# A change to a kernel

A Trainium2 kernel in raw Bass. Each change is traced through the code before it is run; then its result is given, and at the end why.

## The inputs

The reference program's inputs, by name, type and shape:

~~~text
x: float32 [32, 32, 256]
ctx_768: float32 [32, 257, 192]
L0_xattn_Wq: float32 [256, 1024]
L0_xattn_Wk: float32 [192, 1024]
L0_xattn_Wv: float32 [192, 1024]
L0_xattn_Wo: float32 [1024, 256]
L0_xattn_bo: float32 [256]
L0_attn_W_qkv: float32 [256, 768]
L0_attn_b_qkv: float32 [768]
L0_attn_W_out: float32 [256, 256]
L0_attn_b_out: float32 [256]
L0_attn_rel_bias: float32 [513, 16]
L0_ffn_w_gate: float32 [704, 256]
L0_ffn_w_up: float32 [704, 256]
L0_ffn_w_down: float32 [256, 704]
L1_xattn_Wq: float32 [256, 256]
L1_xattn_bq: float32 [256]
L1_xattn_Wk: float32 [192, 256]
L1_xattn_bk: float32 [256]
L1_xattn_Wv: float32 [192, 256]
L1_xattn_bv: float32 [256]
L1_xattn_Wo: float32 [256, 256]
L1_xattn_bo: float32 [256]
L1_attn_Wq: float32 [256, 256]
L1_attn_Wk: float32 [256, 256]
L1_attn_Wv: float32 [256, 256]
L1_attn_gamma: float32 [1]
L1_ffn_W: float32 [256, 256]
L1_ffn_b: float32 [256]
L1_ffn_V_r: float32 [256, 32]
L1_ffn_C: float32 [256, 32]
L2_xattn_w_q: float32 [256, 1024]
L2_xattn_w_k: float32 [192, 1024]
L2_xattn_w_v: float32 [192, 1024]
L2_xattn_w_o: float32 [1024, 256]
L2_xattn_b_o: float32 [256]
L2_attn_key_w: float32 [256, 256]
L2_attn_key_b: float32 [256]
L2_attn_vq_w: float32 [512, 256]
L2_attn_out_w: float32 [256, 256]
L2_attn_out_b: float32 [256]
L2_ffn_gate_w: float32 [256, 8]
L2_ffn_gate_b: float32 [8]
L2_ffn_w1: float32 [8, 256, 1024]
L2_ffn_b1: float32 [8, 1024]
L2_ffn_w2: float32 [8, 1024, 256]
L2_ffn_b2: float32 [8, 256]
L3_xattn_ln1_g: float32 [256]
L3_xattn_ln1_b: float32 [256]
L3_xattn_ln2_g: float32 [192]
L3_xattn_ln2_b: float32 [192]
L3_xattn_Wq: float32 [256, 256]
L3_xattn_bq: float32 [256]
L3_xattn_Wk: float32 [192, 256]
L3_xattn_bk: float32 [256]
L3_xattn_Wv: float32 [192, 256]
L3_xattn_bv: float32 [256]
L3_xattn_Wo: float32 [256, 256]
L3_xattn_bo: float32 [256]
L3_attn_Wq: float32 [256, 256]
L3_attn_bq: float32 [256]
L3_attn_Wk: float32 [256, 256]
L3_attn_bk: float32 [256]
L3_attn_Wv: float32 [256, 256]
L3_attn_bv: float32 [256]
L3_attn_Wo: float32 [256, 256]
L3_attn_bo: float32 [256]
L3_ffn_Wg: float32 [256, 8]
L3_ffn_bg: float32 [8]
L3_ffn_W1: float32 [8, 256, 1024]
L3_ffn_b1: float32 [8, 1024]
L3_ffn_W2: float32 [8, 1024, 256]
L3_ffn_b2: float32 [8, 256]
~~~

## The kernel

This version passes the check below. Parts that the changes do not touch are left out, as marked.

~~~python
from contextlib import ExitStack
import numpy as np
import concourse.bass as bass
from concourse import mybir
ALU = mybir.AluOpType
ACT = mybir.ActivationFunctionType
F32 = mybir.dt.float32
F32R = mybir.dt.float32r
U32 = mybir.dt.uint32
BF16 = mybir.dt.bfloat16
AX = mybir.AxisListType
P = 128
BATCH, SEQ, D = 32, 32, 256
TOKENS = BATCH * SEQ
TILES = TOKENS // P
PER_TILE = P // SEQ
CD = D // P
HALF = 512
EPS = 1e-5
class Core:
    def __init__(self, nc, ctx, dram):
        self.nc, self.dram = nc, dram
        self.x = ctx.enter_context(nc.sbuf_tensor("x", [P, TILES, D], F32))
        self.xn = ctx.enter_context(nc.sbuf_tensor("xn", [P, TILES, D], F32))
        self.xnT = ctx.enter_context(nc.sbuf_tensor("xnT", [P, CD, TOKENS], F32))
        self.ident = ctx.enter_context(nc.sbuf_tensor("ident", [P, P], F32))
        self.neghalf = ctx.enter_context(nc.sbuf_tensor("neghalf", [P, TILES], F32))
        KV, CTX = dram["ctx_768"].shape[1:]
        self.partsT = nc.dram_tensor("ctx_partsT", (BATCH, P, 2, 2, KV + 1), F32, kind="Internal").ap()
        self.partsN = nc.dram_tensor("ctx_partsN", (BATCH, P, 2, 3 * P), F32, kind="Internal").ap()
        self.bank = [ctx.enter_context(nc.psum_tensor(f"bank{i}", [P, 512], F32)) for i in range(8)]
class Stage:
    def __init__(self, core, ctx, name):
        self.core, self.ctx, self.name, self.sems = core, ctx, name, []
        ctx.callback(self.end)
# ... lines 36 to 38 left out
    def sb(self, name, shape, dt=F32):
        return self.ctx.enter_context(self.core.nc.sbuf_tensor(f"{self.name}_{name}", shape, dt))
    def sem(self, name):
        self.sems.append(self.core.nc.alloc_semaphore(f"{self.name}_{name}"))
        return self.sems[-1]
class Chain:
    def __init__(self, eng, sem, start=0):
        self.eng, self.sem, self.n, self.start = eng, sem, 0, start
    def __call__(self, instruction):
        self.n += 1
        instruction.then_inc(self.sem, 1)
# ... lines 50 to 58 stand in the diff
        self.rstd = st.sb("ln_rstd", [P, TILES])
        self.stats_done = st.sem("ln_stats_done")
        self.mv_ready = st.sem("ln_mv_ready")
# ... lines 62 to 71 stand in the diff
            for t in half:
                dve.wait_ge(self.stats_done, t + 1)
                nc.vector.bn_aggr(self.mv[:, t, :], self.stats[:, t, :]).then_inc(self.mv_ready, 1)
        if meanwhile:
            meanwhile()
        for h, half in enumerate(self.HALVES):
            dve.wait_ge(self.rstd_ready, h + 1)
            for t in half:
                nc.vector.tensor_scalar(xn[:, t, :], x[:, t, :], self.mv[:, t, 0:1], self.rstd[:, t:t + 1],
# ... lines 81 to 86 stand in the diff
            if self.twice:
                veps = nc.gpsimd.tensor_scalar(self.veps[:, of], self.mv[:, of, 1], 1.0 + EPS, EPS * EPS, ALU.mult, ALU.add)
            else:
                veps = nc.gpsimd.tensor_scalar(self.veps[:, of], self.mv[:, of, 1], EPS, None, ALU.add)
            veps.then_inc(self.veps_done, 1)
            pool.wait_ge(self.veps_done, h + 1)
            nc.gpsimd.tensor_tensor(self.rstd[:, of], self.veps[:, of], self.core.neghalf[:, of],
                                    ALU.pow).then_inc(self.rstd_ready, 1)
# ... lines 95 to 101 stand in the diff
            if t % 4 == 3:
                last.then_inc(self.turned, 1)
    def act(self, act, group=None):
        core = self.core
        for g in range(TILES // 4) if group is None else [group]:
            act.wait_ge(self.turned, g + 1)
# ... lines 108 to 119 stand in the diff
        cT = st.sb("cT", [R, D])
# ... lines 121 to 124 left out
        w_ready = st.sem("w_ready")
# ... lines 126 to 131 stand in the diff
            sp.dma_start(vT[:, :], d["L1_ffn_V_r_T"]).then_inc(loaded, 16)
# ... lines 133 to 135 left out
        @block.gpsimd
# ... lines 137 to 145 stand in the diff
            for c in range(CD):
# ... lines 147 to 149 left out
            for t in range(TILES):
                if t % 4 == 0:
                    pe.wait_ge(ln.xnT_ready, CD * (t // 4 + 1))
                if t >= 4:
                    pe.wait_ge(x_done, t - 3)
                y = core.bank[4 + t % 4][:, 0:D]
                tok = slice(t * P, (t + 1) * P)
# ... lines 157 to 163 left out
        def _(dve):
# ... lines 165 to 171 left out
            for t in range(TILES):
                dve.wait_ge(y_done, t + 1)
# ... lines 174 to 179 stand in the diff
        self.core = core
        self.COLS = core.dram["L0_ffn_w"].shape[1]
        self.N = self.COLS // self.PIECES
        self.BLOCKS = self.N // Fp4.BLOCK
        self.kept = core.nc.dram_tensor("fp4_w_quantised", (P, self.COLS), F32, kind="Internal").ap()
        self.loaded = ctx.enter_context(core.nc.semaphore("fp4_w_loaded"))
# ... lines 186 to 189 left out
    def piece(self, i):
        return slice(i * self.N, (i + 1) * self.N)
    def slot(self, i):
        return 5 + 2 * i
class ContextNorm:
    def __init__(self, core, ctx):
        nc = core.nc
        self.core, self.KV = core, core.dram["ctx_768"].shape[1]
        self.KCH = self.KV // P
        assert self.KV == self.KCH * P + 1
        self.BLOCKS = BATCH * self.KCH
        self.stat = ctx.enter_context(nc.sbuf_tensor("ctx_stat", [P, 3, self.KCH, BATCH], F32))
        self.ends = nc.dram_tensor("ctx_ends", (BATCH, 3), F32, kind="Internal").ap()
        self.rows = nc.dram_tensor("ctx_rows", (3, BATCH, self.KV), F32, kind="Internal").ap()
def stage_wide_attention(core, name, wq, wk, wv, wo, bo, first, cn=None, qw=None):
    nc, d = core.nc, core.dram
    HEADS, GROUP, HD = 16, 4, 64
    KV, CTX = d["ctx_768"].shape[1:]
# ... lines 208 to 213 left out
    GROUPS = HEADS // GROUP
    UNITS = PER_TILE * GROUPS
    ALL = TILES * UNITS
# ... lines 217 to 219 left out
    PIECES = 4
    FOLD = (4, 10, 12, 14)
# ... lines 222 to 230 stand in the diff
        wk_s = st.sb("wk", [P, QCH, 2 * P])
        wv1, wv2 = st.sb("wv1", [P, INNER]), st.sb("wv2", [P, INNER])
        if first:
# ... lines 234 to 238 left out
        last = st.sb("last", [P, 2, BATCH])
# ... lines 240 to 249 left out
        if cn:
            KCH = cn.KCH
            raw = st.sb("raw", [P, PER_TILE, KCH, CTX])
            stats, mv = st.sb("stats", [P, 2, KCH, 6]), st.sb("mv", [P, KCH, BATCH, 2])
            veps, half = st.sb("veps", [P, KCH, BATCH]), st.sb("half", [P, 2, KCH])
# ... lines 255 to 260 left out
            stats_done, mv_ready = st.sem("stats_done"), st.sem("mv_ready")
# ... lines 262 to 277 left out
        if first:
# ... lines 279 to 286 left out
        turned = st.sem("turned")
# ... lines 288 to 293 stand in the diff
        block = ctx.enter_context(nc.Block())
# ... lines 295 to 304 left out
        def unit_of(n):
            return n // UNITS, n % UNITS // GROUPS, n % GROUPS
        def T_ready(eng, j, b):
            if first:
                eng.wait_ge(ctx_split, (j * PER_TILE + b) * PIECES + 2)
            else:
                eng.wait_ge(T_loaded[b], (j + 1) * 16)
        def N_ready(eng, j, b):
            if first:
                eng.wait_ge(ctx_split, (j * PER_TILE + b + 1) * PIECES)
# ... lines 315 to 398 left out
        def _(pool):
# ... lines 400 to 402 left out
            def split(n, piece):
# ... lines 404 to 407 left out
                if piece == 0:
                    pool.wait_ge(T_loaded[b], (i + 1) * 48)
                    if i:
                        pool.wait_ge(oT_ready, (i - 1) * UNITS + (b + 1) * GROUPS)
                        pool.wait_ge(ctx_kept[b], i * 32)
                    done = nc.gpsimd.tensor_scalar(hi, raw, 1.0, None, ALU.mult)
                elif piece == 1:
                    pool.wait_ge(ctx_split, n * PIECES + 1)
                    done = nc.gpsimd.tensor_tensor(lo, raw, hi, ALU.subtract)
                elif piece == 2:
                    pool.wait_ge(N_loaded[b], (i + 1) * 32)
                    nc.gpsimd.tensor_tensor(rows, rows, last_row[:, n % 2:n % 2 + 1, :].broadcast_to([P, 2, CTX]), ALU.subtract).then_inc(ctx_moved, 1)
                    pool.wait_ge(ctx_moved, n + 1)
                    done = nc.gpsimd.tensor_scalar(row_hi, rows, 1.0, None, ALU.mult)
                else:
                    pool.wait_ge(ctx_split, n * PIECES + 3)
                    nc.gpsimd.tensor_tensor(second_lo, rows[:, :, P:CTX], row_hi[:, :, P:CTX], ALU.subtract)
                    done = nc.gpsimd.tensor_tensor(first_lo, rows[:, :, 0:P], row_hi[:, :, 0:P], ALU.subtract)
                done.then_inc(ctx_split, 1)
# ... lines 427 to 429 left out
            if first:
                pads()
# ... lines 432 to 440 stand in the diff
            else:
# ... lines 442 to 448 left out
                nc.gpsimd.tensor_scalar(veps_last[:, :], mv_last[:, 1:2], EPS, None, ALU.add).then_inc(veps_last_ready, 1)
                pool.wait_ge(veps_last_ready, 1)
                for k in range(2):
                    nc.gpsimd.tensor_tensor(stat_last[:, 1 + k:2 + k], veps_last[:, :], half[0:BATCH, k, 0:1], ALU.pow).then_inc(stat_last_ready, 1)
                for n in range(BATCH):
                    pool.wait_ge(mv_ready, (n + 1) * KCH)
                    nc.gpsimd.tensor_copy(cn.stat[:, 0, :, n], mv[:, :, n, 0]).then_inc(stat_ready, 1)
                    nc.gpsimd.tensor_scalar(veps[:, :, n], mv[:, :, n, 1], EPS, None, ALU.add).then_inc(veps_ready, 1)
# ... lines 457 to 462 stand in the diff
                bank, filled = [(M0, m0_filled), (M1, m1_filled)][m]
# ... lines 464 to 611 left out
            def normalise(n):
                act.wait_ge(rsum_ready, n + 1)
                nc.scalar.mul(probs[:, n % RING, :], probs[:, n % RING, :], rsum[:, n % RING:n % RING + 1]).then_inc(norm_ready, 1)
# ... lines 615 to 660 left out
        def _(dve):
# ... lines 662 to 700 left out
            def moments(n):
                dve.wait_ge(stats_done, (n + 1) * KCH)
                for c in range(KCH):
                    nc.vector.bn_aggr(mv[:, c, n, :], stats[:, n % 2, c, :]).then_inc(mv_ready, 1)
# ... lines 705 to 751 left out
            for t in range(ALL + UNITS):
                j, s = divmod(t, UNITS)
                ahead, behind = j + 1 < TILES, j > 0
                if ahead and s - 1 in FOLD:
# ... lines 756 to 760 left out
                if ahead and s - 1 in FOLD:
# ... lines 762 to 766 left out
                if ahead and s == 3:
                    queries(j + 1)
                if t == UNITS - 1:
# ... lines 770 to 775 stand in the diff
                        quantise(i, o)
                if cn and t < ALL:
                    n, c = divmod(t, GROUPS)
                    if c < KCH:
                        statistics(n, c)
                    elif c == KCH:
# ... lines 782 to 787 stand in the diff
    KV, CTX = d["ctx_768"].shape[1:]
# ... lines 789 to 794 left out
    GROUPS = HEADS // GROUP
    UNITS = PER_TILE * GROUPS
    ALL = TILES * UNITS
# ... lines 798 to 800 left out
    VALUES, TAKE, PROJECT, ADD = (6, 8), (7, 9), 10, 11
# ... lines 802 to 808 stand in the diff
        wk_s = st.sb("wk", [P, 2, D])
# ... lines 810 to 816 left out
        last = st.sb("last", [P, 2, BATCH])
# ... lines 818 to 841 left out
        turned = st.sem("turned")
        probsT_hi_ready, probsT_ready = st.sem("probsT_hi_ready"), st.sem("probsT_ready")
        pv_done, oT_ready = st.sem("pv_done"), st.sem("oT_ready")
# ... lines 845 to 850 stand in the diff
        def key_step(t):
            return (t // GROUPS + 1, t % GROUPS // 2) if t % 2 == 0 and t // GROUPS + 1 < BATCH else None
# ... lines 853 to 885 left out
        def _(pool):
# ... lines 887 to 898 left out
            def normalise(n):
                pool.wait_ge(rsum_ready, n + 1)
                nc.gpsimd.tensor_scalar(probs[:, n % RING, :], probs[:, n % RING, :], rsum[:, n % RING:n % RING + 1], None, ALU.mult).then_inc(norm_ready, 1)
# ... lines 902 to 906 left out
            for t in range(ALL + NORM):
                j, s = divmod(t, UNITS)
                if NORM <= t:
                    normalise(t - NORM)
# ... lines 911 to 918 left out
                if 0 < j < TILES and s < BLOCKS_AT:
                    spread(j, UNITS - BLOCKS_AT + s)
# ... lines 921 to 928 stand in the diff
                pe.wait_ge(wq_loaded, 32)
# ... lines 930 to 936 left out
            def keys(n, c):
                b, of = n % PER_TILE, slice(c * P, (c + 1) * P)
# ... lines 939 to 1097 left out
        def _(dve):
# ... lines 1099 to 1116 left out
            def probsT_lo(n):
                dve.wait_ge(probsT_hi_ready, n + 1)
                hi, lo = [x[:, n // 2 % PAIRS, :, n % 2, :] for x in probsT]
                nc.vector.tensor_tensor(lo, TB[n % 2][:, 0:2 * P].rearrange("p (c n) -> p c n", c=2), hi, ALU.subtract).then_inc(probsT_ready, 1)
            def add(j):
                dve.wait_ge(m2_filled, j * 3 + 3)
                nc.vector.tensor_tensor(core.x[:, j, :], core.x[:, j, :], M2[:, 0:D], ALU.add).then_inc(x_done, 1)
# ... lines 1124 to 1128 left out
            for t in range(ALL + UNITS):
                j, s = divmod(t, UNITS)
# ... lines 1131 to 1138 left out
                if t == UNITS - 1:
# ... lines 1140 to 1145 stand in the diff
                         d["L0_xattn_bo"], True, qw=qw)
# ... lines 1147 to 1154 left out
def stage_attn0(core, qw):
    nc, d = core.nc, core.dram
    HEADS, HD = 16, 16
    HPC = P // HD
    SCALE = HD ** -0.5
    PAIR = 2
    RING = 4
# ... lines 1162 to 1168 stand in the diff
        bo = st.sb("bo", [P, D])
# ... lines 1170 to 1199 left out
        x_done = st.sem("x_done")
# ... lines 1201 to 1205 left out
        def spread_keys(eng, t, c):
# ... lines 1207 to 1209 left out
            return eng.tensor_tensor(k_heads[:, t % 2, c], k.broadcast_to(full), m.broadcast_to(full), ALU.mult)
# ... lines 1211 to 1220 left out
        def _(pool):
            ln.pool(pool)
# ... lines 1223 to 1229 stand in the diff
                if s < TILES:
# ... lines 1231 to 1235 left out
                if SOFT <= s < TILES + SOFT:
# ... lines 1237 to 1241 left out
                    nc.gpsimd.tensor_tensor(s_sub[:, z], s_rel[:, z], s_max[:, z].unsqueeze(2).broadcast_to([P, HEADS, SEQ]),
                                            ALU.subtract).then_inc(sub_ready, 1)
# ... lines 1244 to 1304 left out
        def _(act):
# ... lines 1306 to 1308 left out
            for t in range(TILES):
                act.wait_ge(v_done, t + 1)
                of = bank[6 + t % 2][:, 0:D].rearrange("p (g i e) -> p i g e", i=PAIR, e=HD)
                for i in range(PAIR):
                    done = nc.scalar.copy(v[:, t, i:HEADS:PAIR, i * HD:(i + 1) * HD], of[:, i])
                done.then_inc(v_ready, 1)
            for s in range(SOFT, TILES + TURN):
# ... lines 1316 to 1321 left out
                if s >= TURN:
# ... lines 1323 to 1326 left out
                    for c in range(CD):
                        done = nc.scalar.activation(oT[:, t % 2, c, :], bank[2 + t % 2][:, c * P:(c + 1) * P], ACT.Identity,
# ... lines 1329 to 1331 left out
        def _(dve):
# ... lines 1333 to 1344 left out
            for s in range(TILES + ADD):
# ... lines 1346 to 1366 left out
                if TURN <= s < TILES + TURN:
# ... lines 1368 to 1371 left out
                    for b in range(PER_TILE):
                        r = slice(b * SEQ, (b + 1) * SEQ)
                        last = nc.vector.transpose(probsT[r, t % 2, :, r], probs[r, t % RING])
                    last.then_inc(probsT_ready, 1)
                if s >= ADD:
                    t = s - ADD
                    dve.wait_ge(y_done, t + 1)
                    nc.vector.tensor_tensor(core.x[:, t, :], core.x[:, t, :], bank[6 + t % 2][:, 0:D], ALU.add).then_inc(x_done, 1)
def stage_one_head(core, name, wq, wk, wv, wo, b_qkv, bo, gamma, ew=None):
    nc, d = core.nc, core.dram
# ... lines 1382 to 1388 stand in the diff
        v = core.xn if soft_theta else st.sb("v", [P, TILES, D])
# ... lines 1390 to 1404 left out
        x_done = st.sem("x_done")
        steps = st.sem("dve_steps")
        if soft_theta:
# ... lines 1408 to 1414 left out
        else:
# ... lines 1416 to 1421 stand in the diff
        @block.sync
        def _(sp):
            for n, m in enumerate([wq, wk, wv]):
                sp.dma_start(w[:, :, n * D:(n + 1) * D], m.rearrange("(c p) n -> p c n", p=P)).then_inc(loaded, 16)
            if soft_theta:
# ... lines 1427 to 1433 left out
        @block.gpsimd
# ... lines 1435 to 1447 stand in the diff
            pe.wait_ge(loaded, 16 * LOADS)
            for n in range(2):
                pe.wait_ge(ln.xnT_ready, CD * (n + 1))
# ... lines 1451 to 1499 left out
        def _(act):
# ... lines 1501 to 1511 left out
            if soft_theta:
                for t in range(TILES):
# ... lines 1514 to 1516 left out
                    for c in range(CD):
                        done = nc.scalar.activation(oT[:, t % 2, c, :], bank[4 + t % 2][:, c * P:(c + 1) * P], ACT.Identity,
# ... lines 1519 to 1521 left out
        def _(dve):
# ... lines 1523 to 1544 left out
            nc.vector.tensor_tensor(sub[:, :, :], logits, smax[:, :].unsqueeze(2).broadcast_to([P, TILES, SEQ]),
                                    ALU.subtract).then_inc(sub_ready, 1)
            dve.wait_ge(probs_ready, 1)
            dve.wait_ge(probsT_zero, 1)
            for b in range(PER_TILE):
                r = slice(b * SEQ, (b + 1) * SEQ)
# ... lines 1551 to 1554 left out
            if not soft_theta:
                step(nc.vector.tensor_scalar(rgamma[:, :], rsum[:, :], gamma_s[:, 0:1], None, ALU.mult))
                dve.wait_ge(x_plus_ready, 1)
                for t in range(TILES):
# ... lines 1559 to 1564 stand in the diff
                if s < TILES:
# ... lines 1566 to 1570 left out
                if s >= 2:
                    t = s - 2
                    dve.wait_ge(y_done, t + 1)
                    nc.vector.tensor_tensor(core.x[:, t, :], core.x[:, t, :], bank[6 + t % 2][:, 0:D], ALU.add).then_inc(x_done, 1)
# ... lines 1575 to 1581 left out
class Fp4:
# ... lines 1583 to 1586 left out
    def __init__(self, st, n):
        self.nc, blocks = st.core.nc, n // self.BLOCK
        self.amax, self.rscale = st.sb("fp4_amax", [P, blocks]), st.sb("fp4_rscale", [P, blocks])
        self.scale = st.sb("fp4_scale", [P, 2, blocks])
        self.mag, self.top = st.sb("fp4_mag", [P, n]), st.sb("fp4_top", [P, n])
        self.q = st.sb("fp4_q", [P, 2, n], BF16)
        self.mag_ready, self.q_ready = st.sem("fp4_mag_ready"), st.sem("fp4_q_ready")
        self.q_signed, self.done = st.sem("fp4_q_signed"), st.sem("fp4_done")
# ... lines 1595 to 1621 left out
def stage_fp4_ffn(core, qw):
# ... lines 1623 to 1632 left out
    with ExitStack() as ctx:
        st = Stage(core, ctx, "fp4")
        ln = Norm(st)
# ... lines 1636 to 1644 left out
        turned, turned_ready = st.sem("turned"), st.sem("turned_ready")
        gate_done, up_done, silu_ready, h_ready = st.sem("gate_done"), st.sem("up_done"), st.sem("silu_ready"), st.sem("h_ready")
        h_turned, hT_ready = st.sem("h_turned"), st.sem("hT_ready")
        y_done, x_done = st.sem("y_done"), st.sem("x_done")
# ... lines 1649 to 1653 left out
        chunk = lambda k: core.xn[:, 2 * k:2 * k + 2, :].rearrange("p t n -> p (t n)")
# ... lines 1655 to 1660 left out
        for k in range(FCH):
# ... lines 1662 to 1667 stand in the diff
            def quantise_x(k):
# ... lines 1669 to 1676 left out
            quantise_h(0)
# ... lines 1678 to 1683 stand in the diff
                pe.wait_ge(fp4.done, X_AT[k] + 1)
                if k:
                    pe.wait_ge(turned_ready, WJOBS + k)
                for c in range(CD):
                    for z in range(2):
                        mm = nc.tensor.transpose(XT[:, (c * 2 + z) * P:(c * 2 + z + 1) * P], core.xn[:, 2 * k + z, c * P:(c + 1) * P], core.ident[:, :])
                mm.then_inc(turned, 1)
# ... lines 1691 to 1789 left out
        def _(dve):
# ... lines 1791 to 1801 left out
            def add(t):
                dve.wait_ge(y_done, t + 1)
                nc.vector.tensor_tensor(core.x[:, t, :], core.x[:, t, :], Y[t % 2][:, 0:D], ALU.add).then_inc(x_done, 1)
            ln.dve(dve)
            dve.wait_ge(ln.xn_ready, TILES)
            for k in range(AHEAD):
                quantise_x(k)
            for s in range(TILES + 2):
# ... lines 1810 to 1812 left out
                if s == 0:
# ... lines 1814 to 1819 stand in the diff
    HALVES = CD * 2
# ... lines 1821 to 1826 left out
    LAG = 3
# ... lines 1828 to 1834 stand in the diff
        bo = st.sb("bo", [P, D])
# ... lines 1836 to 1860 left out
        y_done, x_done = st.sem("y_done"), st.sem("x_done")
# ... lines 1862 to 1882 left out
        def _(pool):
            for a in (decay, vT, dv):
# ... lines 1885 to 1891 stand in the diff
            for i in range(HALVES):
# ... lines 1893 to 1900 left out
        def _(pe):
            ln.pe(pe)
            pe.wait_ge(loaded, 16 * 8)
            for r, (kind, n, c) in enumerate(PROJ):
                if c == 0 and kind == "v":
                    pe.wait_ge(ln.xnT_ready, CD * (n + 1))
# ... lines 1907 to 2026 left out
    def __init__(self, st, experts, wg, bg, logits):
        self.core, self.E, self.wg_dram, self.bg_dram, self.logits = st.core, experts, wg, bg, logits
        full = [P, TILES, experts]
        self.wg, self.bg = st.sb("gate_w", [P, CD, experts]), st.sb("gate_b", [P, experts])
        self.number = st.sb("gate_number", [P, experts])
        self.sub, self.probs, self.mask = st.sb("gate_sub", full), st.sb("gate_probs", full), st.sb("gate_mask", full)
        self.second, self.weight = st.sb("gate_second", full), st.sb("gate_weight", full)
        self.most, self.total = st.sb("gate_most", [P, TILES]), st.sb("gate_total", [P, TILES])
        self.top, self.index = st.sb("gate_top", [P, TILES, 8]), st.sb("gate_index", [P, TILES, 8], U32)
        self.place = st.sb("gate_place", [P, TILES, 8])
        self.loaded = st.sem("gate_loaded")
        self.logits_done, self.sub_ready = st.sem("gate_logits_done"), st.sem("gate_sub_ready")
        self.exp_ready, self.ready = st.sem("gate_exp_ready"), st.sem("gate_ready")
# ... lines 2040 to 2044 left out
        core, nc = self.core, self.core.nc
# ... lines 2046 to 2084 left out
    def __init__(self, core, ctx, outer):
        nc, d = core.nc, core.dram
        self.core, self.d = core, d
        self.E, _, self.FF = d["L2_ffn_w1"].shape
        self.FCH = self.FF // P
        self.CAPACITY = int(1.25 * TOKENS / self.E)
        self.SLOTS = self.E * self.CAPACITY
        self.w1 = [ctx.enter_context(nc.sbuf_tensor("moecap_w1_early", [P, self.EARLY, CD, self.FF], F32))]
        self.w2 = [ctx.enter_context(nc.sbuf_tensor("moecap_w2_early", [P, self.EARLY, self.FCH, D], F32))]
        self.xin = nc.dram_tensor("moecap_xin", (self.SLOTS + 2 * TOKENS, D + 1), F32, kind="Internal").ap()
        self.acc = nc.dram_tensor("moecap_acc", (2 * TOKENS + self.SLOTS, D), F32, kind="Internal").ap()
        self.loaded = [outer.enter_context(nc.semaphore(f"moecap_w_loaded{e}")) for e in range(self.E)]
        self.cleared = outer.enter_context(nc.semaphore("moecap_cleared"))
# ... lines 2098 to 2114 left out
class TopTwo:
    LOWEST = -1e30
    def __init__(self, st, experts, wg, bg, logits):
        self.core, self.E, self.wg_dram, self.bg_dram, self.logits = st.core, experts, wg, bg, logits
        full = [P, TILES, experts]
        self.wg, self.bg = st.sb("gate_w", [P, CD, experts]), st.sb("gate_b", [P, experts])
        self.number, self.falling = st.sb("gate_number", [P, experts]), st.sb("gate_falling", [P, experts])
        self.of, self.left, self.equal = st.sb("gate_of", full), st.sb("gate_left", full), st.sb("gate_equal", full)
        self.most = st.sb("gate_most", [P, 2, TILES])
        self.index = st.sb("gate_index", [P, 2, TILES])
        self.picked = st.sb("gate_picked", [P, 2, TILES, experts])
        self.mask = st.sb("gate_mask", full, BF16)
        self.gap, self.second = st.sb("gate_gap", [P, TILES]), st.sb("gate_second", [P, TILES])
        self.share = st.sb("gate_share", [P, 2, TILES])
        self.up_to, self.up_to_b = st.sb("gate_up_to", [P, 2, P]), st.sb("gate_up_to_b", [P, 2, P], BF16)
        self.loaded, self.const_ready = st.sem("gate_loaded"), st.sem("gate_const_ready")
        self.logits_done, self.mask_ready = st.sem("gate_logits_done"), st.sem("gate_mask_ready")
        self.ranked, self.gap_ready, self.exp_ready = st.sem("gate_ranked"), st.sem("gate_gap_ready"), st.sem("gate_exp_ready")
# ... lines 2133 to 2143 left out
        core, nc, E = self.core, self.core.nc, self.E
# ... lines 2145 to 2152 left out
    def rank(self, pe, h, out):
        nc, E, first = self.core.nc, self.E, h * 4
# ... lines 2155 to 2167 left out
        of = slice(h * 4, h * 4 + 4)
# ... lines 2169 to 2171 left out
        of, shape = slice(h * 4, h * 4 + 4), [P, 4, E]
# ... lines 2173 to 2198 left out
def stage_moe_capacity(core, cw):
# ... lines 2200 to 2203 left out
    with ExitStack() as ctx:
        st = Stage(core, ctx, "moecap")
        cw.rest(st)
        xk = [st.sb(f"x{k}", [P, TILES, D + 1]) for k in range(TOP)]
        ln = Norm(st, xn=xk[0][:, :, 0:D])
# ... lines 2209 to 2242 left out
        added = st.sem("added")
# ... lines 2244 to 2268 left out
        def _(pool):
# ... lines 2270 to 2272 left out
            nc.gpsimd.tensor_scalar(begins[:, :], gate.number[:, :], float(CAPACITY), None, ALU.mult).then_inc(begins_ready, 1)
# ... lines 2274 to 2280 stand in the diff
                for t in half:
# ... lines 2282 to 2291 left out
        def _(pe):
            ln.pe(pe)
            for h in range(2):
                pe.wait_ge(ln.xnT_ready, CD * (h + 1))
# ... lines 2296 to 2456 left out
class ExpertWeights:
    TOP = 2
    def __init__(self, core, ctx):
        nc, d = core.nc, core.dram
        self.core, self.d = core, d
        self.E, _, self.FF = d["L3_ffn_W1"].shape
        self.FCH = self.FF // P
        self.BLOCKS = (self.TOP * TOKENS + self.E * (P - 1)) // P
        self.w1 = ctx.enter_context(nc.sbuf_tensor("moe_w1", [P, self.E, CD, self.FF], F32))
        self.w2 = ctx.enter_context(nc.sbuf_tensor("moe_w2", [P, self.E, self.FCH, D], F32))
        self.xin = nc.dram_tensor("moe_xin", (self.BLOCKS * P, D + 1), F32, kind="Internal").ap()
        self.loaded = ctx.enter_context(nc.semaphore("moe_w_loaded"))
        self.cleared = ctx.enter_context(nc.semaphore("moe_cleared"))
# ... lines 2470 to 2474 left out
def stage_moe(core, ew):
# ... lines 2476 to 2480 left out
    with ExitStack() as ctx:
        st = Stage(core, ctx, "moe")
        xk = [st.sb(f"x{k}", [P, TILES, D + 1]) for k in range(TOP)]
        ln = Norm(st, xn=xk[0][:, :, 0:D])
# ... lines 2485 to 2494 left out
        before = st.sb("before", [P, TILES + 1, E])
        first = st.sb("first", [P, TILES, E])
# ... lines 2497 to 2527 left out
        added, stored = st.sem("added"), st.sem("stored")
# ... lines 2529 to 2541 left out
        def _(sp):
# ... lines 2543 to 2557 left out
            for t in range(TILES):
                sp.wait_ge(added, (t + 1) * TOP)
                sp.dma_start(out[:, t, :], core.x[:, t, :]).then_inc(stored, 16)
            sp.wait_ge(stored, TILES * 16)
        @block.gpsimd
# ... lines 2563 to 2569 stand in the diff
                for k in range(TOP):
                    nc.gpsimd.indirect_dma_start(xin, bass.IndirectOffsetOnAxis(ap=slot_u[:, k, t:t + 1], axis=0),
# ... lines 2572 to 2578 left out
        def _(pe):
            ln.pe(pe)
            pe.wait_ge(ln.xnT_ready, 2 * CD)
# ... lines 2582 to 2750 left out
def stage_xattn3(core, cn):
    nc, d = core.nc, core.dram
    KV, CTX = d["ctx_768"].shape[1:]
    KCH = cn.KCH
# ... lines 2755 to 2759 left out
    with ExitStack() as ctx:
        st = Stage(core, ctx, "xattn3")
        ln = Norm(st, twice=True)
# ... lines 2763 to 2773 left out
        rstd = st.sb("rstd", [P, TILES, KV])
# ... lines 2775 to 2778 left out
        negmax, rsum, shift = st.sb("negmax", [P, 2]), st.sb("rsum", [P, 2]), st.sb("shift", [P, 2])
# ... lines 2780 to 2793 left out
        turned, probsT_ready, pv_done = st.sem("turned"), st.sem("probsT_ready"), st.sem("pv_done")
        rsum_ready, shift_ready, o_ready = st.sem("rsum_ready"), st.sem("shift_ready"), st.sem("o_ready")
        o_turned, oT_ready = st.sem("o_turned"), st.sem("oT_ready")
        a_done, aT_ready = st.sem("a_done"), st.sem("aT_ready")
        y_done, x_done, bo_added = st.sem("y_done"), st.sem("x_done"), st.sem("bo_added")
        bank = [b[:, :] for b in core.bank]
# ... lines 2800 to 2805 stand in the diff
        @block.sync
# ... lines 2807 to 2849 left out
        def _(pool):
            ln.pool(pool)
            def moments(t):
                if t >= RING:
                    pool.wait_ge(pv_done, t - RING + 1)
                of = cn.stat[:, 0:2, :, t * PER_TILE:(t + 1) * PER_TILE].rearrange("p k c b -> p b c k")
                nc.gpsimd.tensor_copy(N[:, t % RING, :, :, CTX:AUG], of).then_inc(moments_ready, 1)
                of = last_stat[:, t * PER_TILE:(t + 1) * PER_TILE, 0:2]
                nc.gpsimd.tensor_copy(N1[:, t % RING, :, CTX:AUG], of).then_inc(moments_ready, 1)
            pool.wait_ge(last_loaded, 16)
# ... lines 2860 to 2870 stand in the diff
                pe.wait_ge(k_loaded, 128)
                for c in range(CD):
                    f = slice(c * P, (c + 1) * P)
# ... lines 2874 to 2984 left out
        def _(act):
# ... lines 2986 to 3001 left out
            def normalise(t):
                act.wait_ge(shift_ready, t + 1)
                if t >= 2:
                    act.wait_ge(o_turned, t - 1)
                nc.scalar.activation(o_norm[:, t % 2, :], OB[t % 2][:, 0:CTX], ACT.Identity, bias=shift[:, t % 2:t % 2 + 1],
                                     scale=rsum[:, t % 2:t % 2 + 1]).then_inc(o_ready, 1)
# ... lines 3008 to 3041 left out
        def _(dve):
# ... lines 3043 to 3072 left out
            def sums(t):
# ... lines 3074 to 3079 left out
                nc.vector.scalar_tensor_tensor(shift[:, z], OB[t % 2][:, CTX:CTX + 1], -1.0, rsum[:, z], ALU.mult, ALU.mult).then_inc(shift_ready, 1)
            def add(n):
                dve.wait_ge(y_done, n + 1)
                both = core.x[:, 2 * n:2 * n + 2, :].rearrange("p t n -> p (t n)")
                nc.vector.tensor_tensor(both, both, Y, ALU.add).then_inc(x_done, 1)
# ... lines 3085 to 3090 left out
            for s in range(TILES + 5):
# ... lines 3092 to 3097 left out
                if s >= 6 and s % 2 == 0:
# ... lines 3099 to 3106 stand in the diff
        loaded = ctx.enter_context(nc.semaphore("x_loaded"))
        with nc.Block() as block:
# ... lines 3109 to 3114 left out
            def _(dve):
                nc.vector.memset(core.neghalf[:, :], -0.5)
        core.out = out
# ... lines 3118 to 3135 left out
def kernel(**inputs):
# ... lines 3137 to 3154 left out
    HEADS, HD = 16, 16
# ... lines 3156 to 3190 left out
    for name, a in data.items():
        arrays[f"in_{name}"] = a
        dram[name] = nc.dram_tensor(f"in_{name}", a.shape, _mybir.dt.from_np(a.dtype), kind="ExternalInput").ap()
# ... lines 3194 to 3197 left out
~~~

## The check

Each version is built for the chip and then run in the instruction-level simulator with its race detector on. The run must end, and the outputs must be finite and agree with the reference within bounds. A version can fail by a data race, a semaphore race, a deadlock, NaN or inf, wrong values, a read of memory that it has not written, or a refusal by the build. The simulator fills memory that was never written with NaN and refuses most reads of bytes that still belong to an earlier tile.

## Change 1, to the kernel above

~~~diff
--- before.py
+++ after.py
@@ -50,9 +50,13 @@
         self.eng.wait_ge(self.sem, self.start + self.n)
 class Norm:
     HALVES = [range(0, TILES // 2), range(TILES // 2, TILES)]
-    def __init__(self, st, twice=False, xn=None):
-        self.core, self.twice = st.core, twice
+    def __init__(self, st, twice=False, xn=None, ahead=False):
+        self.core, self.twice, self.ahead = st.core, twice, ahead
         self.xn = st.core.xn[:, :, :] if xn is None else xn
+        self.turned = st.sem("ln_turned")
+        self.xnT_ready = st.sem("ln_xnT_ready")
+        if ahead:
+            return
         self.stats = st.sb("ln_stats", [P, TILES, 6])
         self.mv = st.sb("ln_mv", [P, TILES, 2])
         self.veps = st.sb("ln_veps", [P, TILES])
@@ -62,10 +66,15 @@
         self.veps_done = st.sem("ln_veps_done")
         self.rstd_ready = st.sem("ln_rstd_ready")
         self.xn_ready = st.sem("ln_xn_ready")
-        self.turned = st.sem("ln_turned")
-        self.xnT_ready = st.sem("ln_xnT_ready")
+    def wait_xn(self, eng, n):
+        if not self.ahead:
+            eng.wait_ge(self.xn_ready, n)
     def dve(self, dve, meanwhile=None):
         nc, x, xn = self.core.nc, self.core.x, self.xn
+        if self.ahead:
+            if meanwhile:
+                meanwhile()
+            return
         for half in self.HALVES:
             for t in half:
                 nc.vector.bn_stats(self.stats[:, t, :], x[:, t, :]).then_inc(self.stats_done, 1)
@@ -81,6 +90,8 @@
                                         ALU.subtract, ALU.mult).then_inc(self.xn_ready, 1)
     def pool(self, pool):
         nc = self.core.nc
+        if self.ahead:
+            return
         for h, half in enumerate(self.HALVES):
             of = slice(half[0], half[-1] + 1)
             pool.wait_ge(self.mv_ready, of.stop)
@@ -95,7 +106,7 @@
     def pe(self, pe, group=None):
         core = self.core
         for t in range(TILES) if group is None else self.HALVES[group]:
-            pe.wait_ge(self.xn_ready, t + 1)
+            self.wait_xn(pe, t + 1)
             for c in range(CD):
                 last = core.nc.tensor.transpose(core.bank[2 * (t // 4) + c][:, (t % 4) * P:(t % 4 + 1) * P],
                                                 self.xn[:, t, c * P:(c + 1) * P], core.ident[:, :])
@@ -108,12 +119,40 @@
             for c in range(CD):
                 core.nc.scalar.copy(core.xnT[:, c, g * HALF:(g + 1) * HALF],
                                     core.bank[2 * g + c][:, :]).then_inc(self.xnT_ready, 1)
+class NextNorm:
+    def __init__(self, st, x_done):
+        self.core, self.x_done = st.core, x_done
+        self.stats, self.mv = st.sb("next_stats", [P, TILES, 6]), st.sb("next_mv", [P, TILES, 2])
+        self.veps, self.rstd = st.sb("next_veps", [P, TILES]), st.sb("next_rstd", [P, TILES])
+        self.shift = st.sb("next_shift", [P, TILES])
+        self.stats_done, self.mv_ready = st.sem("next_stats_done"), st.sem("next_mv_ready")
+        self.veps_done, self.rstd_ready = st.sem("next_veps_done"), st.sem("next_rstd_ready")
+        self.shift_ready, self.xn_ready = st.sem("next_shift_ready"), st.sem("next_xn_ready")
+    def moments(self, dve, t, added):
+        nc = self.core.nc
+        dve.wait_ge(self.x_done, added)
+        nc.vector.bn_stats(self.stats[:, t, :], self.core.x[:, t, :]).then_inc(self.stats_done, 1)
+        dve.wait_ge(self.stats_done, t + 1)
+        nc.vector.bn_aggr(self.mv[:, t, :], self.stats[:, t, :]).then_inc(self.mv_ready, 1)
+    def factor(self, pool, t, shift=False):
+        nc, of = self.core.nc, slice(t, t + 1)
+        pool.wait_ge(self.mv_ready, t + 1)
+        nc.gpsimd.tensor_scalar(self.veps[:, of], self.mv[:, t, 1:2], EPS, None, ALU.add).then_inc(self.veps_done, 1)
+        pool.wait_ge(self.veps_done, t + 1)
+        nc.gpsimd.tensor_tensor(self.rstd[:, of], self.veps[:, of], self.core.neghalf[:, of], ALU.pow).then_inc(self.rstd_ready, 1)
+        if shift:
+            pool.wait_ge(self.rstd_ready, t + 1)
+            nc.gpsimd.tensor_tensor(self.shift[:, of], self.mv[:, t, 0:1], self.rstd[:, of], ALU.mult).then_inc(self.shift_ready, 1)
+    def normalise(self, dve, t):
+        dve.wait_ge(self.rstd_ready, t + 1)
+        self.core.nc.vector.tensor_scalar(self.core.xn[:, t, :], self.core.x[:, t, :], self.mv[:, t, 0:1], self.rstd[:, t:t + 1],
+                                          ALU.subtract, ALU.mult).then_inc(self.xn_ready, 1)
 def stage_low_rank(core):
     nc, d = core.nc, core.dram
     LOADS = 4
     with ExitStack() as ctx:
         st = Stage(core, ctx, "lowrank")
-        ln = Norm(st)
+        ln = Norm(st, ahead=True)
         R = d["L1_ffn_V_r"].shape[1]
         wT = st.sb("wT", [P, CD, D])
         vT = st.sb("vT", [R, D])
@@ -126,6 +165,7 @@
         b_added = st.sem("b_added")
         y_done = st.sem("y_done")
         x_done = st.sem("x_done")
+        next_ln = NextNorm(st, x_done)
         block = ctx.enter_context(nc.Block())
         @block.sync
         def _(sp):
@@ -137,9 +177,11 @@
         def _(pool):
             ln.pool(pool)
             pool.wait_ge(loaded, 16 * LOADS)
-            pool.wait_ge(ln.xn_ready, TILES)
+            ln.wait_xn(pool, TILES)
             for t in range(TILES):
                 nc.gpsimd.tensor_tensor(core.x[:, t, :], core.x[:, t, :], b[:, :], ALU.add).then_inc(b_added, 1)
+            for t in range(TILES):
+                next_ln.factor(pool, t)
         @block.tensor
         def _(pe):
             pe.wait_ge(loaded, 16 * LOADS)
@@ -174,6 +216,11 @@
                 dve.wait_ge(b_added, t + 1)
                 nc.vector.tensor_tensor(core.x[:, t, :], core.x[:, t, :], core.bank[4 + t % 4][:, 0:D],
                                         ALU.add).then_inc(x_done, 1)
+                next_ln.moments(dve, t, t + 1)
+                if t >= 2:
+                    next_ln.normalise(dve, t - 2)
+            for t in (TILES - 2, TILES - 1):
+                next_ln.normalise(dve, t)
 class QuantWeights:
     PIECES, RING, FIRST, STEPS = 12, 3, 10, 8
     def __init__(self, core, ctx):
@@ -222,9 +269,11 @@
     VALUES = (6, 7, 8, 9)
     PROJECT = {11: range(0, 3), 13: range(3, 6), 15: range(6, 8)}
     M_FILLS, M_START = 1 + GROUPS, 3
+    FACTOR = 10 if first else 8
+    MOMENTS, NORMALISE = 2 * UNITS + 1, 2 * UNITS + 9
     with ExitStack() as ctx:
         st = Stage(core, ctx, name)
-        ln = Norm(st)
+        ln = Norm(st, ahead=not first)
         wq_s = st.sb("wq", [P, CD, INNER])
         wo_s = st.sb("wo", [P, QCH, D])
         bo_s = st.sb("bo", [P, D])
@@ -288,6 +337,7 @@
         probsT_hi_ready, probsT_ready = st.sem("probsT_hi_ready"), st.sem("probsT_ready")
         pv_done, oT_ready = st.sem("pv_done"), st.sem("oT_ready")
         aT_ready, x_done = st.sem("aT_ready"), st.sem("x_done")
+        next_ln = NextNorm(st, x_done)
         banks = [b[:, :] for b in core.bank]
         SB, TB, (OB, M0, M1, M2) = banks[0:2], banks[2:4], banks[4:8]
         START = [(M0, M1), (SB[0], SB[1]), (OB, M2), (M0, M1)]
@@ -432,9 +482,12 @@
                 for n in range(UNITS - SPLIT):
                     split(*divmod(n, PIECES))
             pool.wait_ge(bo_loaded, 16)
-            pool.wait_ge(ln.xn_ready, TILES)
+            ln.wait_xn(pool, TILES)
             if first:
                 for n in range(UNITS - SPLIT, BATCH * PIECES):
+                    done, piece_of = divmod(n, PIECES)
+                    if piece_of == 0 and done >= FACTOR and (done - FACTOR) % PER_TILE == 0:
+                        next_ln.factor(pool, (done - FACTOR) // PER_TILE)
                     split(*divmod(n, PIECES))
                     if n - (UNITS - SPLIT) < TILES:
                         add_bias(n - (UNITS - SPLIT))
@@ -457,6 +510,10 @@
                     pool.wait_ge(veps_ready, n + 1)
                     for k in range(2):
                         nc.gpsimd.tensor_tensor(cn.stat[:, 1 + k, :, n], veps[:, :, n], half[:, k, :], ALU.pow).then_inc(stat_ready, 1)
+                    if n >= FACTOR and (n - FACTOR) % PER_TILE == 0:
+                        next_ln.factor(pool, (n - FACTOR) // PER_TILE)
+            for t in range((BATCH - 1 - FACTOR) // PER_TILE + 1, TILES):
+                next_ln.factor(pool, t)
         @block.tensor
         def _(pe):
             def queries(j, m, chunks):
@@ -770,6 +827,10 @@
                     dve.wait_ge(bo_added, TILES)
                 if behind and s == UNITS - 1:
                     add(j - 1)
+                if t >= MOMENTS and (t - MOMENTS) % UNITS == 0:
+                    next_ln.moments(dve, (t - MOMENTS) // UNITS, (t - MOMENTS) // UNITS + 1)
+                if t >= NORMALISE and (t - NORMALISE) % UNITS == 0:
+                    next_ln.normalise(dve, (t - NORMALISE) // UNITS)
                 if qw:
                     i, o = divmod(t - qw.FIRST, qw.STEPS)
                     if 0 <= i < qw.PIECES:
@@ -782,6 +843,8 @@
                         moments(n)
                     elif n == 0:
                         last_statistics()
+            next_ln.moments(dve, TILES - 1, TILES)
+            next_ln.normalise(dve, TILES - 1)
 def stage_clipped_attention(core, name, wq, wk, wv, wo, bo, bq, bk, bv, clamp):
     nc, d = core.nc, core.dram
     HEADS, GROUP, HD = 16, 4, 16
@@ -802,7 +865,7 @@
     BLOCKS = PER_TILE * CD * 2
     with ExitStack() as ctx:
         st = Stage(core, ctx, name)
-        ln = Norm(st)
+        ln = Norm(st, ahead=True)
         wq_s = st.sb("wq", [P, CD, D])
         wo_s = st.sb("wo", [P, CD, D])
         bo_s = st.sb("bo", [P, D])
@@ -845,6 +908,7 @@
         aT_ready, x_done = st.sem("aT_ready"), st.sem("x_done")
         banks = [b[:, :] for b in core.bank]
         SB, TB, (OB, QB, KB, M2) = banks[0:2], banks[2:4], banks[4:8]
+        next_ln = NextNorm(st, x_done)
         block = ctx.enter_context(nc.Block())
         def unit_of(n):
             return n // UNITS, n % UNITS // GROUPS, n % GROUPS
@@ -921,8 +985,11 @@
                 if t < TILES:
                     if t == 0:
                         pool.wait_ge(bo_loaded, 16)
-                        pool.wait_ge(ln.xn_ready, TILES)
+                        ln.wait_xn(pool, TILES)
                     nc.gpsimd.tensor_tensor(core.x[:, t, :], core.x[:, t, :], bo_s[:, :], ALU.add).then_inc(bo_added, 1)
+                if 0 < j < TILES and s == ADD + 2:
+                    next_ln.factor(pool, j - 1)
+            next_ln.factor(pool, TILES - 1)
         @block.tensor
         def _(pe):
             def queries(j):
@@ -1140,6 +1207,10 @@
                     dve.wait_ge(bo_added, TILES)
                 if j and s == ADD:
                     add(j - 1)
+                if j and s == ADD + 1:
+                    next_ln.moments(dve, j - 1, j)
+                if j and s == ADD + 4:
+                    next_ln.normalise(dve, j - 1)
 def stage_xattn0(core, qw):
     d = core.dram
     stage_wide_attention(core, "xattn0", d["L0_xattn_Wq"], d["L0_xattn_Wk_T"], d["L0_xattn_Wv"], d["L0_xattn_Wo"],
@@ -1162,7 +1233,7 @@
     SOFT, SUM, TURN, WO, ADD = 1, 2, 3, 4, 5
     with ExitStack() as ctx:
         st = Stage(core, ctx, "attn0")
-        ln = Norm(st)
+        ln = Norm(st, ahead=True)
         w = st.sb("w", [P, CD, 3 * D])
         wo = st.sb("wo", [P, CD, D])
         b_cols = st.sb("b_cols", [P, 6])
@@ -1223,7 +1294,7 @@
             nc.gpsimd.memset(v[:, :, :, :], 0.0).then_inc(v_zero, 1)
             nc.gpsimd.memset(probsT[:, :, :, :], 0.0).then_inc(probsT_zero, 1)
             pool.wait_ge(loaded, 16 * LOADS)
-            pool.wait_ge(ln.xn_ready, TILES)
+            ln.wait_xn(pool, TILES)
             for t in range(TILES):
                 nc.gpsimd.tensor_tensor(core.x[:, t, :], core.x[:, t, :], bo[:, :], ALU.add).then_inc(bo_added, 1)
             for s in range(TILES + SUM):
@@ -1382,7 +1453,7 @@
     soft_theta = gamma is None
     with ExitStack() as ctx:
         st = Stage(core, ctx, name)
-        ln = Norm(st)
+        ln = Norm(st, ahead=True)
         w = st.sb("w", [P, CD, 3 * D])
         qT = st.sb("qT", [P, CD, TOKENS])
         kT = st.sb("kT", [P, CD, TOKENS])
@@ -1416,6 +1487,8 @@
             gamma_s, x_plus, rgamma = st.sb("gamma", [P, 1]), st.sb("x_plus", [P, TILES, D]), st.sb("rgamma", [P, TILES])
             x_plus_ready = st.sem("x_plus_ready")
             LOADS = 4
+        if not soft_theta:
+            next_ln = NextNorm(st, x_done)
         bank = [b[:, :] for b in core.bank]
         S = bank[0][:, 0:TILES * SEQ]
         block = ctx.enter_context(nc.Block())
@@ -1435,13 +1508,15 @@
         def _(pool):
             ln.pool(pool)
             nc.gpsimd.memset(probsT[:, :, :], 0.0).then_inc(probsT_zero, 1)
-            pool.wait_ge(ln.xn_ready, TILES)
+            ln.wait_xn(pool, TILES)
             if soft_theta:
                 pool.wait_ge(loaded, 16 * LOADS)
                 for t in range(TILES):
                     nc.gpsimd.tensor_tensor(core.x[:, t, :], core.x[:, t, :], bo_s[:, :], ALU.add).then_inc(bo_added, 1)
             else:
                 nc.gpsimd.tensor_tensor(x_plus[:, :, :], core.x[:, :, :], core.xn[:, :, :], ALU.add).then_inc(x_plus_ready, 1)
+                for t in range(TILES):
+                    next_ln.factor(pool, t)
         @block.tensor
         def _(pe):
             ln.pe(pe)
@@ -1559,6 +1634,11 @@
                     dve.wait_ge(pv_done, t + 1)
                     nc.vector.scalar_tensor_tensor(core.x[:, t, :], bank[2 + t % 2][:, 0:D], rgamma[:, t:t + 1], x_plus[:, t, :],
                                                    ALU.mult, ALU.add).then_inc(x_done, 1)
+                    next_ln.moments(dve, t, t + 1)
+                    if t >= 2:
+                        next_ln.normalise(dve, t - 2)
+                for t in (TILES - 2, TILES - 1):
+                    next_ln.normalise(dve, t)
                 return
             dve.wait_ge(bo_added, TILES)
             for s in range(TILES + 2):
@@ -1662,6 +1742,7 @@
             r = rows_of(k)
             jobs.append(([w_down[:, j, k * P:k * P + r] for j in range(CD)], wdT[0:r, k, :], r))
         WJOBS = len(jobs)
+        next_ln = NextNorm(st, x_done)
         block = ctx.enter_context(nc.Block())
         @block.gpsimd
         def _(pool):
@@ -1678,6 +1759,10 @@
             quantise_x(AHEAD)
             for t in range(1, TILES):
                 quantise_h(t)
+                if t >= 2:
+                    next_ln.factor(pool, t - 2)
+            for t in (TILES - 2, TILES - 1):
+                next_ln.factor(pool, t)
         @block.tensor
         def _(pe):
             def turn_x(k):
@@ -1814,6 +1899,10 @@
                     quantise_x(AHEAD)
                 if s >= 2:
                     add(s - 2)
+                    next_ln.moments(dve, s - 2, s - 1)
+                if s >= 3:
+                    next_ln.normalise(dve, s - 3)
+            next_ln.normalise(dve, TILES - 1)
 def stage_scan(core, cw):
     nc, d = core.nc, core.dram
     HD = 16
@@ -1828,7 +1917,7 @@
     EVICT, QSUM, OUT = 4, 6, (8, 10, 12, 14)
     with ExitStack() as ctx:
         st = Stage(core, ctx, "scan")
-        ln = Norm(st)
+        ln = Norm(st, ahead=True)
         w = st.sb("w", [P, CD, 3 * D])
         wo = st.sb("wo", [P, CD, D])
         bk = st.sb("bk", [P, CD])
@@ -1885,7 +1974,7 @@
                 nc.gpsimd.memset(a[:, :, :, 0:1], 0.0).then_inc(first_zero, 1)
             ln.pool(pool)
             pool.wait_ge(loaded, 16 * 8)
-            pool.wait_ge(ln.xn_ready, TILES)
+            ln.wait_xn(pool, TILES)
             for t in range(TILES):
                 nc.gpsimd.tensor_tensor(core.x[:, t, :], core.x[:, t, :], bo[:, :], ALU.add).then_inc(bo_added, 1)
             pool.wait_ge(proj_taken, len(PROJ))
@@ -2274,7 +2363,7 @@
             nc.gpsimd.tensor_scalar(own[:, :, :], rows[:, :, :], float(SLOTS + 1), None, ALU.add).then_inc(begins_ready, 1)
             pool.wait_ge(cw.cleared, 32)
             pool.wait_ge(rows_ready, TOP)
-            pool.wait_ge(ln.xn_ready, TILES)
+            ln.wait_xn(pool, TILES)
             for h, half in enumerate(Norm.HALVES):
                 pool.wait_ge(slots_ready, h + 1)
                 pool.wait_ge(copied, h + 1)
@@ -2563,7 +2652,7 @@
         def _(pool):
             ln.pool(pool)
             pool.wait_ge(ew.cleared, 16)
-            pool.wait_ge(ln.xn_ready, TILES)
+            ln.wait_xn(pool, TILES)
             pool.wait_ge(copied, 2)
             pool.wait_ge(slots_ready, 1)
             for t in range(TILES):
@@ -2800,6 +2889,7 @@
         SB, TB, OT, OB, A, Y = bank[0:2], bank[2], bank[3], bank[4:6], bank[6], bank[7]
         Q, QK1, QK2 = bank[4:6], bank[6], bank[7]
         EXTRA = bank[6:8]
+        next_ln = NextNorm(st, x_done)
         block = ctx.enter_context(nc.Block())
         def tile_rows(a, t):
             return a[t * PER_TILE:(t + 1) * PER_TILE]
@@ -2860,11 +2950,13 @@
             for t in range(RING):
                 moments(t)
             pool.wait_ge(o_loaded, 80)
-            pool.wait_ge(ln.xn_ready, TILES)
+            ln.wait_xn(pool, TILES)
             for t in range(TILES):
                 nc.gpsimd.tensor_tensor(core.x[:, t, :], core.x[:, t, :], bo[:, :], ALU.add).then_inc(bo_added, 1)
             for t in range(RING, TILES):
                 moments(t)
+            for t in range(TILES):
+                next_ln.factor(pool, t)
         @block.tensor
         def _(pe):
             def extra_columns():
@@ -3099,8 +3191,18 @@
                     if s == 6:
                         dve.wait_ge(bo_added, TILES)
                     add((s - 6) // 2)
+                if s >= 8 and s % 2 == 0:
+                    for t in (s - 8, s - 7):
+                        next_ln.moments(dve, t, (s - 8) // 2 + 1)
+                if s >= 10 and s % 2 == 0:
+                    for t in (s - 10, s - 9):
+                        next_ln.normalise(dve, t)
                 if 0 <= s - 2 < TILES:
                     sums(s - 2)
+            for t in (TILES - 2, TILES - 1):
+                next_ln.moments(dve, t, TILES // 2)
+            for t in range(TILES - 4, TILES):
+                next_ln.normalise(dve, t)
 def program(nc, dram, out):
     with ExitStack() as ctx:
         core = Core(nc, ctx, dram)
~~~

### Trace

1. Hunks in order.
 - `Norm` gains `ahead`: only `turned` and `xnT_ready` are made, `dve` runs just `meanwhile`, `pool` returns, `wait_xn` is empty.
 - `NextNorm` is new: five small tiles, six semaphores, and `moments` (DVE), `factor` (Pool), `normalise` (DVE, writes `core.xn`).
 - lowrank: ahead, plus a next norm. wide attention: `ahead=not first`, plus a next norm with `FACTOR`, `MOMENTS`, `NORMALISE`. clipped: ahead, plus a next norm.
 - attn0, scan: ahead only. one_head: ahead, plus a next norm when `not soft_theta`. fp4 and xattn3: own `Norm`, plus a next norm. moe and moe_capacity: `wait_xn` only, not ahead.

2. Does each ahead stage have a producer of `core.xn`? The stage calls in `program` are left out. Layer prefixes suggest xattn0, attn0, fp4, clipped, one_head with gamma, lowrank, wide with `cn`, scan, moecap, xattn3, one_head with soft theta, moe. Under that order every ahead stage follows a stage with `NextNorm`: attn0 follows the first wide stage, clipped follows fp4, scan follows the second wide stage, soft theta follows xattn3. The stages after attn0, scan, moecap and soft theta keep their own norm. The printed pieces fit, though the order itself is not printed.

3. `NextNorm` internals. `bn_stats` on x comes after `dve.wait_ge(self.x_done, added)`. `bn_aggr` comes after `stats_done` reaches `t + 1`. The Trainium skill's Vector engine page warns that same-engine read-after-write needs a semaphore; both pairs have one. Pool waits for `mv_ready`, then `veps_done`, before `pow`. `normalise` waits for `rstd_ready`, which follows `mv_ready` through Pool. Each semaphore has one incrementing engine, and tiles come in ascending order. Operands are [P,1], [P,2] or [P,6] slices or [P,256] rows in SBUF, and Pool touches no PSUM. `core.neghalf[:, of]` is set to -0.5 at the load block. `shift` is never written or read, since no call passes `shift=True`.

4. lowrank. With no statistics read of `core.x`, can Pool's bias add race? No other access to x is printed before `dve.wait_ge(b_added, t + 1)`, so removing the wait costs nothing. DVE at t=0: add, moments(0). At t=2: moments(2), normalise(0). At t=7: moments(7), normalise(5); then 6 and 7. Pool finishes eight adds and enters factor(0), which needs only moments(0), so there is no cycle. Does normalise(0) overwrite tile 0 before PE transposes it? `y_done` 3 follows `pe.wait_ge(ln.xnT_ready, CD * (t // 4 + 1))`, so group 0 is already turned and copied. normalise(4) runs at t=6 after `y_done` 7, which needs group 1.

5. Wide, DVE counts. UNITS = 4*4 = 16 and ALL = 128, so the loop is range(144). `add(j - 1)` runs at t = 16j+15: add(0) at 31, add(7) at 143. MOMENTS = 33 gives moments(0) at 33, moments(3) at 81, moments(6) at 129; the tail handles 7. NORMALISE = 41 gives 0 at 41 and 6 at 137; the tail handles 7. The x_done values asked for are 1..8, each after its add. normalise(0) follows add(0), whose product uses queries built from the turned tile 0, so that overwrite follows the read. Tile 4 is rewritten at t=105, long after queries(4).

6. Wide first, Pool. `divmod(n, PIECES)` makes `done` a batch number. Factors come before batches 10, 14, 18, 22, 26, 30 for tiles 0..5; the tail range((31-10)//4+1, 8) gives 6 and 7. Can Pool and DVE hold each other? factor(0) waits for DVE t=33, which is in batch 8; batch 10 begins at unit 40, so the split held back is nearly two batches ahead. Batch 9's piece 0 waits for `oT_ready` (2-1)*16+2*4 = 24, below 33. In the middle, factor(3) before batch 22 needs DVE t=81, and batch 22 begins at unit 88. Last in the loop, factor(5) before batch 30 needs t=113 against unit 120. In the other direction, normalise(0) at t=41 needs factor(0), which precedes split 10. PE's exact lead is left out; seven units of slack remain.

7. Wide second, Pool. FACTOR = 8: after batch n = 8, 12, .. 28 come tiles 0..5, then the tail 6, 7. Batch n's statistics sit at t = 4n+c, with the local `moments(n)` at c == KCH, so batch 8 ends by t=35. factor(0) then has mv from t=33, and normalise(0) waits at 41. At n=28 it ends by t=115; moments(5) is at 113 and normalise(5) at 121. No cycle appears.

8. Clipped. DVE adds at s=11 (ADD), runs moments at 12 and normalise at 15; Pool factors at s=13. UNITS is 16, so ADD+4 = 15 exists. For j=8 DVE handles tile 7 inside range(144), and Pool's trailing factor(7) serves it. Pool at 16j+13 has already issued its `normalise(t - NORM)`. DVE up to 16j+12 consumes probabilities that were turned after that normalising, hence of older units. DVE's lag lines are left out; nothing printed closes a cycle.

9. one_head with gamma. Pool reads `core.xn` into `x_plus`, and DVE later overwrites xn. `dve.wait_ge(x_plus_ready, 1)` stands before the loop, and `pv_done` follows the PE transposes. Factors start after x_plus, so they can proceed. For soft theta, `v` aliases `core.xn`; the products feeding v use xnT, so they come after the transposes of their group; the copy lines are left out.

10. fp4. `core.xn` holds quantised chunks. DVE at s=3 runs add(1), moments(1), normalise(0); at s=9 add(7), moments(7), normalise(6); then 7. Pool runs factor(t-2) after quantise_h(t), so factor(0) follows quantise_h(2) while DVE is at s=3 with its own tile work ahead of the add. Chunk 0 was turned before tile 1's y, and `y_done` closes that read; tile 6 is rewritten only after y of tile 7.

11. xattn3. s runs 0..12; adds at 6, 8, 10, 12 give x_done 1..4. moments for tiles 0,1 at s=8 ask for 1, 2,3 at s=10 ask for 2, 4,5 at s=12 ask for 3, then 6,7 ask for 4. normalise runs 0,1 at s=10 and 2,3 at s=12, with 4..7 after. Each `both` add covers tiles 2n, 2n+1, matching the counts. Pool's factors follow `moments(7)`, which waits for `pv_done` 8-RING; `sums(7)` at s=9 precedes the first normalise at s=10, so Pool is not held by it.

12. Space and order. `NextNorm` adds 88 floats, 352 bytes per partition, partly offset where `ahead` drops the old tiles; the total cannot be formed. All `NextNorm` calls stand after `x_done` is defined. The printed `xn_ready` waits on ahead stages all go through `wait_xn`.

13. Weighing. No fault was found. The riskiest new access is DVE's overwrite of `core.xn` in lowrank and one_head, closed by `y_done` after `xnT_ready` and by `x_plus_ready`. The remaining danger is a Pool/DVE cycle in left-out lag lines, or space in the first wide stage. The forecast is that the version passes.

Verdict before the run: it passes the check (chance of passing: 82 in 100).

### Result

The version passed the check. It also gave the right result on a Trainium2 chip.

## Why change 1 passed

A near version deadlocked:

~~~text
DeadlockException: Deadlock detected!
simulate(): machine quiescent with 29 timeline(s) still parked — deadlock:
  core 0 I-14799: parked on SemWait { wait: SyncWait { sync_type: semaphore, id: 153, ant_name: Some("xattn2_oT_ready"), wait_mode: sem_ge_imm, wait_value: Some(40), wait_reg: None }, receive_overhead_ns: 0 }
  core 0 I-14983: parked on SemWait { wait: SyncWait { sync_type: semaphore, id: 114, ant_name: Some("xattn2_mv_ready"), wait_mode: sem_ge_imm, wait_value: Some(22), wait_reg: None }, receive_overhead_ns: 35 }
[cut]
~~~

From that version to this one:

~~~diff
--- before.py
+++ after.py
@@ -270,5 +270,5 @@
     PROJECT = {11: range(0, 3), 13: range(3, 6), 15: range(6, 8)}
     M_FILLS, M_START = 1 + GROUPS, 3
-    FACTOR = 10
+    FACTOR = 10 if first else 8
     MOMENTS, NORMALISE = 2 * UNITS + 1, 2 * UNITS + 9
     with ExitStack() as ctx:
~~~

The weakest place is in the second wide stage, between Pool's per-batch loop and DVE's `normalise`. Pool issues `next_ln.factor` only after `pool.wait_ge(mv_ready, (n + 1) * KCH)`. DVE supplies that count in `moments(n)`, at `c == KCH`. With KCH = 2, the value that fits the message, this is t = 4n + 2.

DVE runs `normalise(0)` at t = 2*16 + 9 = 41, and there waits for the reciprocal root from factor(0). With `FACTOR = 10`, Pool first needs mv_ready 11*2 = 22, which comes from moments(10) at t = 42. DVE cannot reach 42 until it passes 41. The message shows `xattn2_mv_ready` parked at 22. The parked partner on the next norm's `rstd_ready` is likely, since the printed part cuts it off; the owner of the `xattn2_oT_ready` wait at 40 is not printed, and it is likely downstream.

`FACTOR = 10 if first else 8` moves factor(0) behind batch 8, whose moments(8) runs at t = 34. The other input, `next_ln.moments` of tile 0, runs at 33. Later tiles keep the same distance: batch 28 needs t = 114, before normalise(5) at 121. The first stage can keep 10, because its printed split waits do not use `mv_ready`, and the last `oT_ready` count that they ask for before factor(0), 24, is reached before t = 41. The rule comes from the code: each in-order queue must reach its increment before the wait that depends on it.

The trace in hindsight. The forecast was right. Step 7 decided it: batch 8's statistics end before t = 41, so factor(0) can precede normalise(0); batch 28 before 121 holds likewise. Recounted, batch 8's moments run at 34 and batch 28's at 114, within the step's bounds of 35 and 115.

Step 13 ranked the overwrite of `core.xn` first, while the near version broke on the Pool and DVE order that step 7 had tested from printed lines.

Step 2 rested on an unprinted stage order, and steps 6, 8, 9 and 12 on left-out lag, copy or space lines. The pass settles the doubts about the build's space and about a cycle in the simulated schedule; the correct chip run shows that one run ended there.

To carry over. When work for a later stage is slotted into two engines' loops, compute for each added wait the loop step at which the other engine makes its increment, including the waits that already stand before the added call in the same loop.
